# A change to a kernel

A Trainium2 kernel in raw Bass. Each change is traced through the code before it is run; then its result is given, and at the end why.

## The inputs

The reference program's inputs, by name, type and shape:

~~~text
L0_attn_x: float32 [2, 1024, 128]
L0_attn_Wq: float32 [128, 128]
L0_attn_Wk: float32 [128, 128]
L0_attn_Wv: float32 [128, 128]
L0_attn_Wp: float32 [128, 128]
L0_attn_bp: float32 [128]
L0_attn_conv_w: float32 [128, 3]
L0_attn_conv_b: float32 [128]
L0_ffn_ln_gamma: float32 [128]
L0_ffn_ln_beta: float32 [128]
L0_ffn_fc1_q: int32 [128, 512]
L0_ffn_fc1_scales: float32 [1, 512]
L0_ffn_fc1_bias: float32 [512]
L0_ffn_fc2_q: int32 [512, 128]
L0_ffn_fc2_scales: float32 [4, 128]
L0_ffn_fc2_bias: float32 [128]
L1_attn_w_qkv: float32 [128, 384]
L1_attn_w_proj: float32 [128, 128]
L1_ffn_router_w: float32 [16, 128]
L1_ffn_Wg: float32 [16, 128, 64]
L1_ffn_Wu: float32 [16, 128, 64]
L1_ffn_Wd: float32 [16, 64, 128]
L1_ffn_Sg: float32 [128, 256]
L1_ffn_Su: float32 [128, 256]
L1_ffn_Sd: float32 [256, 128]
L1_ffn_shared_gate_w: float32 [128, 1]
~~~

## The kernel

This version passes the check below. Parts that the changes do not touch are left out, as marked.

~~~python
import concourse.bass as bass
from concourse import mybir
from contextlib import ExitStack
F32 = mybir.dt.float32
F32R = mybir.dt.float32r
BF16 = mybir.dt.bfloat16
I32 = mybir.dt.int32
U32 = mybir.dt.uint32
ALU = mybir.AluOpType
ACT = mybir.ActivationFunctionType
AX = mybir.AxisListType
P = 128
D = 128
B, S = 2, 1024
TILES = B * S // P
CT = 4
CW = CT * P
NC = TILES // CT
H, HD = 16, 8
F = 512
FB = F // P
E_, FE, FS = 16, 64, 256
NU = E_ * FE // P + FS // P
NR = E_ + 1
EPS = 1e-5
TB = S // P
G, GH = 4, 4
SL = 32
SCALE = HD ** -0.5
FFN0, LIN, FFN1, MOE0, CAUSAL, MOE1 = range(6)
FFNS = (FFN0, FFN1)
MOES = (MOE0, MOE1)
W_Q, W_KV, W_QKV, W_R, W_END = 0, 128, 384, 768, 786
C_ID, C_MA, C_MB, C_BM, C_HS, C_IO, C_COS, C_SIN, C_SEL = 0, 128, 256, 384, 512, 528, 544, 608, 672
C_END = C_SEL + NU * P
S_S1, S_B1, S_GA, S_BE, S_CW, S_CB, S_END = 0, 4, 8, 9, 10, 13, 14
R_B2, R_BP, R_S2, R_END = 0, 128, 256, 768
B_BLOCKS = [(c, j) for c in range(2) for j in range(4 * c + 4)]
A_BLOCKS = [(3, 0), (2, 0), (1, 0), (0, 0), (4, 0), (5, 0), (6, 0), (7, 0), (7, 1), (6, 1), (5, 1), (4, 1)]
NBLK = len(B_BLOCKS)
STEPS = B * G
def schedule():
    at = {}
    def put(engine, s, k, stage, *args):
        s, k = s + k // NBLK, k % NBLK
        at.setdefault((engine, s, k), []).append((stage, *args))
    for t in range(TB + 1):
        for engine in ("pe", "act"):
# ... lines 49 to 53 left out
    for s in range(-1, STEPS + 1):
        if s + 1 < STEPS:
# ... lines 56 to 62 stand in the diff
                if last:
                    continue
# ... lines 65 to 67 left out
                if s % G == G - 1:
# ... lines 69 to 71 left out
                    put("dve", s, k + 6, "update", 4 * CAUSAL + 2 * (s // G) + c)
    for L, k in ((18, 4), (19, 8)):
# ... lines 74 to 81 stand in the diff
    for L, k in ((20, 7), (21, 10)):
        put("dve", 4, k, "moments", L)
        put("pool", 4, k, "norm", L)
        put("dve", 4, k + 2, "norm", L)
    for engine in ("pe", "act", "dve"):
        put(engine, 7, 2, "ln", 20)
    put("pe", 7, 4, "route", 20)
    for engine in ("dve", "act"):
        put(engine, 7, 5, "route", 20)
    put("dve", 7, 6, "weigh", 20)
    for engine in ("pe", "act"):
# ... lines 93 to 95 left out
def macaron(nc, x_in, wa_in, wp_in, gw_in, uw_in, dw_in, q1_in, q2_in, small_in, rows_in, const_in, out):
    ctx = ExitStack()
    with ctx:
        def sb(name, shape, dt=F32):
            return ctx.enter_context(nc.sbuf_tensor(name, shape, dt))
        def sem(name):
            return ctx.enter_context(nc.semaphore(name))
        x = sb("x", [P, TILES, D])
        uh = sb("uh", [P, TILES * P], F32R)
        ul = sb("ul", [P, TILES * P], F32R)
        stats = sb("stats", [P, CT, 6])
        mv = sb("mv", [P, 2, CT, 2])
        rs = sb("rs", [P, 2, 3, CT])
# ... lines 109 to 114 left out
        wp = sb("wp", [P, 2, P])
        late = sb("late", [P, 2 * 2 * H * SL], F32R)
        w1h, w1l = late[:, 0:F], late[:, F:2 * F]
        stg = late[:, :].rearrange("p (r h n) -> p r h n", r=2, h=2 * H)
        gh = sb("gh", [P, NU * P], F32R)
        gl = sb("gl", [P, NU * P], F32R)
        vh = sb("vh", [P, NU * P], F32R)
        vl = sb("vl", [P, NU * P], F32R)
# ... lines 123 to 128 stand in the diff
        identb = sb("identb", [P, P], BF16)
        mask_kq = sb("mask_kq", [P, P], BF16)
# ... lines 131 to 133 left out
        rope = sb("rope", [P, 2, TB, HD])
        sel = sb("sel", [3 * NR, NU, P], BF16)
        VX = 2 * TB * H * (HD + 1)
        arena = sb("arena", [P, 2 * GH * CW + VX])
        work = sb("work", [P, 8 * CW])
# ... lines 139 to 145 stand in the diff
        ysb = work[:, o:o + 2 * CW].rearrange("p (r n) -> p r n", r=2); o += 2 * CW
        ytok = work[:, o:o + TB * D].rearrange("p (t d) -> p t d", t=TB); o += TB * D
        ra = work[:, o:o + 2 * D].rearrange("p (h d) -> p h d", d=HD); o += 2 * D
        rb = work[:, o:o + 2 * D].rearrange("p (h d) -> p h d", d=HD); o += 2 * D
# ... lines 150 to 165 left out
        qta = sb("qta", [P, G + 2, S], F32R)
        kt = sb("kt", [P, G + 2, S], F32R)
        kza = [sb(f"kza{i}", [P, GH, CW], F32R) for i in range(3)]
        qtb = sb("qtb", [P, 2, S], F32R)
        stm = sb("stm", [P, 2, CT, GH, SL], F32R)
        raw_a = arena[:, 0:W_END]
        raw_c = arena[:, 1024:1024 + C_END]
        raw_g = arena[:, 3072:3072 + NU * P]
        raw_u = arena[:, 4352:4352 + NU * P]
        rows = arena[:, 5632:5632 + R_END]
        raw_q = work[:, 0:2 * F].bitcast(I32).rearrange("p (a n) -> p a n", a=2)
        w1f = work[:, 2 * F:3 * F]
        PADS = S + 2
        uf = arena[:, 0:2 * PADS].rearrange("p (b t) -> p b t", b=B)
        o = 2 * PADS
        qf = arena[:, o:o + S]; o += S
        kf = arena[:, o:o + S].rearrange("p (t d) -> p t d", t=TB); o += S
# ... lines 183 to 191 stand in the diff
        den = work[:, o:o + 4 * H].rearrange("p (r e h) -> p r e h", r=2, e=2); o += 4 * H
        rden = work[:, o:o + 4 * H].rearrange("p (r e h) -> p r e h", r=2, e=2)
        pb = arena[:, 0:2 * GH * CW].rearrange("p (r h n) -> p r h n", r=2, h=GH)
        va = arena[:, 2 * GH * CW:].rearrange("p (b t h d) -> p b t h d", b=B, t=TB, h=H)
        bank = [ctx.enter_context(nc.psum_tensor(f"bank{i}", [P, CW], F32)) for i in range(8)]
        T, ACC = bank[0], bank[7]
        x_loaded = [sem(f"x_loaded{c}") for c in range(NC)]
# ... lines 199 to 204 stand in the diff
        stats_ready, rstd_ready, norm_ready, xadd_ready = (
            sem("stats_ready"), sem("rstd_ready"), sem("norm_ready"), sem("xadd_ready"))
        ub_ready = sem("ub_ready")
        ln_t, ft_ready, split_ready = sem("ln_t"), sem("ft_ready"), sem("split_ready")
        lg_ready = sem("lg_ready")
        x_ready, acc_ready = sem("x_ready"), sem("acc_ready")
        dch, pch, ach = sem("dve_chain"), sem("pool_chain"), sem("act_chain")
        y_full, h_ready = sem("y_full"), sem("h_ready")
        g_full, sg_ready, hm_ready = sem("g_full"), sem("sg_ready"), sem("hm_ready")
        down_done = sem("down_done")
# ... lines 215 to 217 left out
        kv_full, ek_ready, kv_ready = sem("kv_full"), sem("ek_ready"), sem("kv_ready")
        s_full, kx_ready, o_full, yt_ready, yt_full, mix_ready = (
            sem("s_full"), sem("kx_ready"), sem("o_full"), sem("yt_ready"), sem("yt_full"), sem("mix_ready"))
        qkv_full, qkv_ready, stg_hi, stg_lo, v_ready = (
            sem("qkv_full"), sem("qkv_ready"), sem("stg_hi"), sem("stg_lo"), sem("v_ready"))
        stg_clear, kz_clear, kz_ready = sem("stg_clear"), sem("kz_clear"), sem("kz_ready")
        kt_full, kt_ready = sem("kt_full"), sem("kt_ready")
        a_full, a_free = sem("a_full"), sem("a_free")
        stm_ready, mx_full, qtb_ready = sem("stm_ready"), sem("mx_full"), sem("qtb_ready")
# ... lines 227 to 237 left out
        def slot(b, g):
            return (g + 2) % G if b == 0 else g + 2
# ... lines 240 to 243 left out
        def tok(c):
            return slice(c * CW, (c + 1) * CW)
# ... lines 246 to 263 left out
        def _(pool):
            chain = [0]
            def link(ins):
                chain[0] += 1
                ins.then_inc(pch, 1)
                pool.wait_ge(pch, chain[0])
            def rstd(L):
                r = L % 2
                pool.wait_ge(stats_ready, L + 1)
                var = mv[:, r, :, 1]
                r1, r2, r3 = (rs[:, r, n, :] for n in range(3))
                t = rtmp[:, r, :]
                link(pool.tensor_scalar(t, var, EPS, None, ALU.add))
# ... lines 277 to 292 stand in the diff
                if L // 4 in FFNS:
# ... lines 294 to 299 stand in the diff
                pool.tensor_copy(va[:, b, i, :, 0:HD],
                                 qkv[:, n % 2, 2 * D:].rearrange("p (h d) -> p h d", h=H)).then_inc(v_ready, 1)
                pool.wait_ge(v_ready, n + 1)
            def alone(s, half):
                b, g = divmod(s, G)
                n = GH * (2 * s + half)
                pool.wait_ge(kt_ready, 2 * (TB * b + CT * (half + 1)))
                pool.wait_ge(v_ready, TB)
                pool.wait_ge(kz_ready, n)
                if s >= 2:
                    pool.wait_ge(b_full, ((s - 2) * NBLK + (12 if half else 8)) * GH)
                for h in range(GH):
                    r = slice(h * SL, (h + 1) * SL)
                    pool.tensor_copy(kz(s, h, half)[r, :], kt[r, slot(b, g), tok(half)].bitcast(F32))\
# ... lines 314 to 329 stand in the diff
            pool.tensor_copy(mask_kq[:, :], raw_c[:, C_MB:C_MB + P])
# ... lines 331 to 346 stand in the diff
                    pool.wait_ge(x_ready, 4 * LIN + 4)
                    pool.memset(va[:, :, :, :, HD:HD + 1], 1.0)
                    pool.wait_ge(x_ready, 4 * FFN1 + 4)
                    link(pool.memset(stg[:, :, :, :].bitcast(F32), 0.0))
# ... lines 351 to 356 stand in the diff
                if i == 1:
                    rstd(19)
            alone(1, 0)
            alone(1, 1)
            for s in range(-1, STEPS):
                for k in range(NBLK):
# ... lines 363 to 368 stand in the diff
                            rstd(todo[1])
                            pool.wait_ge(rstd_ready, todo[1] + 1)
# ... lines 371 to 373 left out
        def _(act):
            chain = [0]
            def link(ins):
                chain[0] += 1
                ins.then_inc(ach, 1)
                act.wait_ge(ach, chain[0])
            act.dma_start(small[:, :], small_in).then_inc(small_loaded, 16)
            act.dma_start(rows, rows_in.to_broadcast([P, R_END])).then_inc(small_loaded, 16)
            act.dma_start(raw_c, const_in).then_inc(c_loaded, 16)
            act.dma_start(raw_a, wa_in).then_inc(a_loaded, 16)
            act.dma_start(wp[:, :, :].rearrange("p a n -> p (a n)"), wp_in).then_inc(a_loaded, 16)
            def ln(L):
                p, c = divmod(L, 4)
                act.wait_ge(ln_t, L + 1)
                if L >= 1:
                    act.wait_ge(split_ready, L)
                dst = ft[:, :]
# ... lines 391 to 397 stand in the diff
                                         scale=small[:, S_GA:S_GA + 1])
# ... lines 399 to 404 stand in the diff
                    act.wait_ge(y_full, m + 1)
                    if m >= 4:
                        act.wait_ge(down_done, m - 3)
                    act.activation(hbuf[:, m % 4, :], bank[1 + m % 4][:, :], ACT.Silu,
                                   bias=small[:, S_B1 + k:S_B1 + k + 1],
                                   scale=small[:, S_S1 + k:S_S1 + k + 1]).then_inc(h_ready, 1)
# ... lines 411 to 414 left out
            def linear(b):
# ... lines 416 to 418 left out
                for c in range(2):
                    n = 2 * b + c
                    act.wait_ge(q_full, n + 1)
                    if b:
                        act.wait_ge(kv_ready, 4)
                    act.activation(relu[:, c, :], bank[1 + c][:, :], ACT.Relu)
                    act.activation(expo[:, c, :], bank[1 + c][:, :], ACT.Exp).then_inc(eq_ready, 1)
                for t in range(4):
                    n = 4 * b + t
                    act.wait_ge(kv_full, n + 1)
                    act.wait_ge(qf_ready, 2 * b + t + 1) if t < 2 else act.wait_ge(kv_ready, n - 1)
                    kp = bank[3 + t][:, :].rearrange("p (t n) -> p t n", t=2)[:, :, 0:D]
# ... lines 431 to 437 stand in the diff
            def weights(r):
                act.wait_ge(cw_full, r + 1)
                act.activation(cwt[:, r % 2, :], T[0:3 * NR, 0:CW // 2].bitcast(BF16), ACT.Copy)\
                    .then_inc(cwt_ready, 1)
            def moe(p):
                r0 = 4 if p == MOE1 else 0
# ... lines 444 to 459 left out
            def qkv_out(b, i):
                n = TB * b + i
                act.wait_ge(qkv_full, n + 1)
                if n >= 2:
                    act.wait_ge(stg_lo, n - 1)
                    act.wait_ge(v_ready, n - 1)
                src = bank[6 + n % 2] if b == 0 else T
                act.activation(qkv[:, n % 2, :], src[:, 0:3 * D], ACT.Copy).then_inc(qkv_ready, 1)
            def parts(b, i, which):
                n = 2 * (TB * b + i) + which
                act.wait_ge(kt_full, n + 1)
# ... lines 471 to 476 stand in the diff
                    act.wait_ge(kz_clear, 1)
                for h in range(GH):
# ... lines 479 to 481 left out
            def causal():
# ... lines 483 to 492 left out
                for s in range(-1, STEPS):
                    for k, (c, j) in enumerate(B_BLOCKS):
                        if s >= 0:
                            blk = s * NBLK + k
                            w = min(CW, CW * (c + 1) - j * P)
                            for h in range(GH):
# ... lines 499 to 502 left out
                                act.activation(pb[:, blk % 2, h, 0:w], bank[1 + n % 3][:, 0:w], ACT.Exp,
                                               scale=SCALE).then_inc(p_ready, 1)
                        for todo in HOOKS.get(("act", s, k), []):
                            if todo[0] == "ln":
                                ln(todo[1])
                            if todo[0] == "qkv":
# ... lines 509 to 514 stand in the diff
                                final(*todo[1:])
                            if todo[0] == "route":
# ... lines 517 to 521 left out
            def yraw(s, c):
# ... lines 523 to 526 left out
                act.activation(ysb[:, n % 2, :], bank[6 + n % 2][:, :], ACT.Copy).then_inc(ysb_ready, 1)
            def final(b, c):
                f = 2 * b + c
                act.wait_ge(fin_full, f + 1)
                if f >= 1:
                    act.wait_ge(*acc_done(4 * CAUSAL + f - 1))
# ... lines 533 to 548 stand in the diff
            moe(MOE1)
        @block.vector
        def _(dve):
            chain = [0]
            def link(ins):
                chain[0] += 1
                ins.then_inc(dch, 1)
                dve.wait_ge(dch, chain[0])
# ... lines 557 to 569 left out
            def norm(L):
# ... lines 571 to 576 left out
                for t in range(CT):
# ... lines 578 to 591 stand in the diff
                src = ft[:, :]
                if p == LIN:
                    src = uf[:, c // 2, 1 + (c % 2) * CW:1 + (c % 2 + 1) * CW]
                if L in (20, 21):
                    dve.wait_ge(b_full, 7 * NBLK * GH)
                link(dve.tensor_copy(uh[:, tok(c)], src))
                dve.tensor_tensor(ul[:, tok(c)], src, uh[:, tok(c)].bitcast(F32), ALU.subtract)\
                    .then_inc(split_ready, 1)
            def update(L, scale, acc=ACC):
                c = L % 4
                dve.wait_ge(*acc_done(L))
                if L < 12:
                    dve.wait_ge(xadd_ready, L + 1)
                xc = x[:, c * CT:(c + 1) * CT, :]
                dve.scalar_tensor_tensor(out=xc, in0=acc[:, :].rearrange("p (t d) -> p t d", t=CT), scalar=scale,
                                         in1=xc, op0=ALU.mult, op1=ALU.add).then_inc(x_ready, 1)
# ... lines 608 to 618 left out
            def linear(b):
# ... lines 620 to 623 left out
                for c in range(2):
                    n = 2 * b + c
                    dve.wait_ge(eq_ready, n + 1)
                    dve.scalar_tensor_tensor(out=qf[:, tok(c)], in0=expo[:, c, :], scalar=1.0, in1=relu[:, c, :],
                                             op0=ALU.min, op1=ALU.add).then_inc(qf_ready, 1)
                moments(4 * LIN + 2 * b + 3)
# ... lines 630 to 653 stand in the diff
                    dve.wait_ge(o_full, n + 1)
                    ov = bank[2 + t][:, :].rearrange("p (t n) -> p t n", t=2)
                    link(dve.tensor_scalar(den[:, t % 2, :, :], ov[:, :, P:P + H], 1e-6, None, ALU.max))
                    link(dve.reciprocal(rden[:, t % 2, :, :], den[:, t % 2, :, :]))
                    if t >= 2:
                        dve.wait_ge(yt_full, n - 1)
                    for e in range(2):
                        ins = dve.tensor_tensor(
                            yt[:, t % 2, e, :].rearrange("p (h d) -> p h d", h=H),
# ... lines 663 to 682 stand in the diff
                    dve.wait_ge(cs_ready, r)
                lv = T[:, 0:CT * 32].rearrange("p (t n) -> p t n", t=CT)
                dve.tensor_copy(dd[:, 1, :], lv[:, :, E_])
                dve.tensor_copy(lg[:, :, :], lv[:, :, 0:NR + 1]).then_inc(lg_ready, 1)
# ... lines 687 to 739 left out
            def tile(b, i):
                n = TB * b + i
                dve.wait_ge(qkv_ready, n + 1)
                dve.wait_ge(stg_clear, 1)
                if n >= 1:
                    dve.wait_ge(stg_lo, n)
                s = stg[:, n % 2, :, :]
                qk = qkv[:, n % 2, 0:2 * D].rearrange("p (h d) -> p h d", d=HD)
                cos = rope[:, 0, i, :].unsqueeze(1).to_broadcast([P, 2 * H, HD])
                dve.tensor_tensor(ra[:, :, :], qk, cos, ALU.mult)
                hh = HD // 2
                for a in range(2):
                    src = slice((1 - a) * hh, (2 - a) * hh)
                    dst = slice(a * hh, (a + 1) * hh)
                    sin = rope[:, 1, i, dst].unsqueeze(1).to_broadcast([P, 2 * H, hh])
                    ins = dve.tensor_tensor(rb[:, :, dst], qk[:, :, src], sin, ALU.mult)
                link(ins)
                link(dve.tensor_tensor(ra[:, :, :], ra[:, :, :], rb[:, :, :], ALU.add))
                if n >= 2:
                    dve.wait_ge(kt_full, 2 * n - 2)
                dve.tensor_copy(s[:, 0:H, 0:2 * HD].rearrange("p h (a d) -> p h a d", a=2),
                                ra[:, 0:H, :].unsqueeze(2).to_broadcast([P, H, 2, HD]))
                dve.tensor_copy(s[:, H:, 0:3 * HD].rearrange("p h (a d) -> p h a d", a=3)[:, :, 0:3:2, :],
                                ra[:, H:, :].unsqueeze(2).to_broadcast([P, H, 2, HD])).then_inc(stg_hi, 1)
                dve.wait_ge(stg_hi, n + 1)
                sf = s.bitcast(F32)
                dve.tensor_tensor(s[:, 0:H, 2 * HD:3 * HD], ra[:, 0:H, :], sf[:, 0:H, 0:HD], ALU.subtract)
                dve.tensor_tensor(s[:, H:, HD:2 * HD], ra[:, H:, :], sf[:, H:, 0:HD], ALU.subtract)\
                    .then_inc(stg_lo, 1)
            def maxima(s, k):
                i, half = A_BLOCKS[k]
                w = min(CW, (i + 1) * P - half * CW)
                for h in range(GH):
                    n = (s * NBLK + k) * GH + h
                    dve.wait_ge(a_full, n + 1)
                    src = bank[4 + n % 2][:, 0:w]
                    dst = mx[:, i, h, half:half + 1]
                    if i * P < half * CW + w:
                        ins = dve.tensor_tensor_reduce(out=src, in0=src, in1=mask_qk[:, CW - w:], scale=1.0,
                                                       scalar=-3e38, op0=ALU.add, op1=ALU.max, accum_out=dst)
                    else:
                        ins = dve.tensor_reduce(dst, src, AX.X, ALU.max)
                    ins.then_inc(a_free, 1)
                    if h == 1:
# ... lines 784 to 791 stand in the diff
                        update(todo[1], 1.0, T)
# ... lines 793 to 796 left out
            def negate(s, half):
# ... lines 798 to 800 left out
                dve.wait_ge(a_free, s * NBLK * GH + (4 if half == 0 else NBLK) * GH)
# ... lines 802 to 805 left out
                if n >= 2:
                    dve.wait_ge(mx_full, n - 1)
                    dve.wait_ge(stm_ready, n - 1)
                st = stm[:, half, :, :, :]
                link(dve.tensor_scalar(st[:, :, :, 3 * HD], m, -1.0, None, ALU.mult))
# ... lines 811 to 822 stand in the diff
                dve.wait_ge(yo_full, n + 1)
# ... lines 824 to 829 left out
                dst = ytok[:, c * CT:(c + 1) * CT, g * GH * HD:(g + 1) * GH * HD]
# ... lines 831 to 833 left out
            def causal():
# ... lines 835 to 848 left out
                for s in range(-1, STEPS):
                    for k in range(CT if s < 0 else 0, NBLK):
# ... lines 851 to 854 left out
                        for todo in HOOKS.get(("dve", s, k), []):
                            if todo[0] == "ln":
                                split(todo[1])
                            if todo[0] == "moments":
# ... lines 859 to 866 stand in the diff
                update(4 * CAUSAL + 3, 1.0, T)
                moments(22)
            dve.wait_ge(q_loaded, 32)
            dve.tensor_scalar(w1f[:, :], raw_q[:, 0, :], -128.0, None, ALU.add).then_inc(w1_ready, 1)
# ... lines 871 to 874 left out
            dve.tensor_tensor(w1l[:, :], w1f[:, :], w1h[:, :].bitcast(F32), ALU.subtract).then_inc(w2_ready, 1)
            dve.wait_ge(small_loaded, 32)
            dve.scalar_tensor_tensor(out=w2[:, :, :].rearrange("p k n -> p (k n)"), in0=raw_q[:, 1, :], scalar=-128.0,
                                     in1=rows[:, R_S2:R_S2 + F], op0=ALU.add, op1=ALU.mult).then_inc(w2_ready, 1)
            split(0)
            norm(1)
# ... lines 881 to 890 stand in the diff
            moe(MOE0)
# ... lines 892 to 894 left out
        def _(pe):
# ... lines 896 to 900 left out
            def mm3(dst, ah, al, bh, bl, start=True, stop=True):
                pe.matmul(dst, ah, bl, start=start, stop=False)
                pe.matmul(dst, al, bh, start=False, stop=False)
                return pe.matmul(dst, ah, bh, start=False, stop=stop)
            def ln(L):
                pe.wait_ge(norm_ready, L + 1)
                t_take(ft_ready, L + 1)
                for t in range(CT):
                    ins = pe.transpose(T[:, t * P:(t + 1) * P], hn[:, L % 2, t, :], ident[:, :])
                ins.then_inc(ln_t, 1)
            def acc_take(L):
                if L:
                    pe.wait_ge(x_ready, L)
# ... lines 914 to 941 left out
            def linear(b):
# ... lines 943 to 948 left out
                for c in range(2):
                    mm3(bank[1 + c][:, :], wh[:, W_Q:W_Q + P], wl[:, W_Q:W_Q + P],
                        uh[:, tok(2 * b + c)], ul[:, tok(2 * b + c)]).then_inc(q_full, 1)
# ... lines 952 to 959 left out
                for i in range(TB):
# ... lines 961 to 966 stand in the diff
                    for e in range(2):
# ... lines 968 to 971 left out
                for t in range(4):
                    pe.wait_ge(yt_ready, 4 * b + t + 1)
                    if t >= 2:
                        pe.wait_ge(mix_ready, 4 * b + t - 1)
# ... lines 976 to 978 left out
                    ins.then_inc(yt_full, 1)
# ... lines 980 to 999 stand in the diff
                c = L % 4
# ... lines 1001 to 1005 left out
            def weights(r):
                pe.wait_ge(cs_ready, r + 1)
                t_take(cwt_ready, r + 1)
                tb = T[0:3 * NR, 0:CW // 2].bitcast(BF16)
                for t in range(CT):
                    ins = pe.transpose(tb[:, t * P:(t + 1) * P], cs[:, t, :, :].rearrange("p a n -> p (a n)"),
                                       identb[:, :])
                ins.then_inc(cw_full, 1)
            def moe(p):
                r0 = 4 if p == MOE1 else 0
                m0 = NC * NU if p == MOE1 else 0
                if p == MOE1:
                    pe.wait_ge(p_ready, STEPS * NBLK * GH)
# ... lines 1019 to 1041 stand in the diff
                            ln(L + 1)
                        if c < 3 and u == 4:
# ... lines 1044 to 1068 left out
            def parts(b, i, which):
# ... lines 1070 to 1084 left out
                ins.then_inc(kt_full, 1)
            def maxima(s, half):
# ... lines 1087 to 1096 stand in the diff
                b, g = divmod(s, G)
                w = min(CW, CW * (c + 1) - j * P)
                pe.wait_ge(p_ready, GH * (blk + 1))
                pe.wait_ge(v_ready, TB * (b + 1))
# ... lines 1101 to 1129 left out
            def causal():
# ... lines 1131 to 1175 left out
                for s in range(-1, STEPS):
                    for k in range(CT if s < 0 else 0, NBLK):
# ... lines 1178 to 1193 left out
                        for todo in HOOKS.get(("pe", s, k), []):
# ... lines 1195 to 1210 left out
                            if todo[0] == "weights":
                                weights(4)
                sums(STEPS * NBLK - 1)
# ... lines 1214 to 1224 stand in the diff
            moe(MOE0)
            causal()
# ... lines 1227 to 1237 left out
    half = HD // 2
# ... lines 1239 to 1250 left out
def kernel(**inputs):
# ... lines 1252 to 1282 left out
    args = [nc.dram_tensor(n, a.shape, mb.dt.from_np(a.dtype), kind="ExternalInput").ap() for n, a in arrays.items()]
# ... lines 1284 to 1287 left out
~~~

## The check

Each version is built for the chip and then run in the instruction-level simulator with its race detector on. The run must end, and the outputs must be finite and agree with the reference within bounds. A version can fail by a data race, a semaphore race, a deadlock, NaN or inf, wrong values, a read of memory that it has not written, or a refusal by the build. The simulator fills memory that was never written with NaN and refuses most reads of bytes that still belong to an earlier tile. The race detector takes semaphore waits and drains, with what follows from them, as order. Queue order serves between TensorE's matmuls and transposes, except in the row-tile case below; on another engine it does not order a compute instruction's write after an earlier compute instruction's read, whatever the distance. It also counts as data races, when nothing orders them, two engines on one PSUM bank and 32-partition quadrant, reads included; two matmuls from different row tiles of one tiling mode into one bank and quadrant; and two Pool instructions in which different Q7 cores both read or both write the same 16 partitions, the cores being counted from each operand's start partition. A wait on an engine's compute instruction covers its earlier compute instructions. Most reads of SBUF or PSUM bytes last written under another tensor's name are refused, padding included.

## Change 1, to the kernel above

~~~diff
--- before.py
+++ after.py
@@ -56,7 +56,7 @@
             for half, k in ((0, 4), (1, 12)):
                 put("dve", s, k, "negate", s + 1, half)
                 put("pe", s, k + 1, "max", s + 1, half)
-                put("dve", s, k + 2, "add", s + 1, half)
+                put("act", s, k + 1, "max", s + 1, half)
         if 0 <= s < STEPS:
             for c, k in ((0, 5), (1, 13)):
                 last = s == STEPS - 1 and c == 1
@@ -74,8 +74,7 @@
         for engine in ("pe", "act", "dve"):
             put(engine, -1, k, "ln", L)
     for t in range(TB):
-        for engine in ("dve", "pool"):
-            put(engine, 1, 3 * t + 1, "rope", 1, t)
+        put("pool", 1, 3 * t, "rope", 1, t)
     for s in range(2, STEPS):
         put("pool", s - 2, 7, "alone", s, 0)
         put("pool", s - 2, 15 if s == G else 11, "alone", s, 1)
@@ -123,6 +122,7 @@
         dw = sb("dw", [P, NU, D])
         small = sb("small", [P, S_END])
         bprow = sb("bprow", [P, D])
+        own = sb("own", [P, 2, 2, CT])
         b2q = sb("b2q", [P, D])
         identr = sb("identr", [P, P], F32R)
         ident = identr[:, :].bitcast(F32)
@@ -139,7 +139,6 @@
         hbuf = work[:, 0:4 * CW].rearrange("p (r n) -> p r n", r=4)
         sg = work[:, 4 * CW:6 * CW].rearrange("p (r n) -> p r n", r=2)
         su = work[:, 6 * CW:8 * CW].rearrange("p (r n) -> p r n", r=2)
-        ub = work[:, 4 * CW:5 * CW].rearrange("p (t d) -> p t d", t=CT)
         w2 = work[:, 5 * CW:6 * CW].rearrange("p (k d) -> p k d", k=FB)
         o = CW
         qkv = work[:, o:o + 6 * D].rearrange("p (r n) -> p r n", r=2); o += 6 * D
@@ -183,9 +182,9 @@
         vx = arena[:, o:o + TB * (D + 1)].rearrange("p (t d) -> p t d", t=TB); o += TB * (D + 1)
         relu = arena[:, o:o + 2 * CW].rearrange("p (r n) -> p r n", r=2); o += 2 * CW
         assert o <= 2 * GH * CW + VX
-        loc = work[:, 6 * CW:6 * CW + S]
+        mix = work[:, 6 * CW:6 * CW + S]
+        wpc = work[:, 4 * CW:4 * CW + 3 * P].rearrange("p (w d) -> p w d", w=3)
         yt = work[:, 0:4 * D].rearrange("p (r t d) -> p r t d", r=2, t=2)
-        mix = loc
         expo = work[:, CW:3 * CW].rearrange("p (r n) -> p r n", r=2)
         o = CW + S
         kx = work[:, o:o + P + H]; o += P + H
@@ -199,6 +198,8 @@
         q_loaded, small_loaded, a_loaded = sem("q_loaded"), sem("small_loaded"), sem("a_loaded")
         c_loaded, g_loaded = sem("c_loaded"), sem("g_loaded")
         dw_loaded, stored = sem("dw_loaded"), sem("stored")
+        rows_ready, borders = sem("rows_ready"), sem("borders")
+        ident_ready = sem("ident_ready")
         consts, w1_ready, w1_hi, w2_ready, prep = (
             sem("consts"), sem("w1_ready"), sem("w1_hi"), sem("w2_ready"), sem("prep"))
         hi_ready = sem("hi_ready")
@@ -277,16 +278,18 @@
                 p = pool.tensor_tensor(r1, t, nhalf[:, :], ALU.pow)
                 if L // 4 not in FFNS:
                     p.then_inc(rstd_ready, 1)
-                    if L // 4 == LIN:
-                        xadd(L, bprow[:, :])
                     return
                 link(p)
                 link(pool.tensor_tensor(t, r1, r1, ALU.mult))
                 link(pool.tensor_tensor(t, t, var, ALU.mult))
                 link(pool.tensor_scalar(t, t, EPS, None, ALU.add))
                 link(pool.tensor_tensor(r2, t, nhalf[:, :], ALU.pow))
+                if L >= 2:
+                    pool.wait_ge(ub_ready, L - 1 if L < 4 else L - 5)
+                pool.tensor_scalar(own[:, r, 0, :], r1, 0.5, 1.0, ALU.mult, ALU.add)
+                link(pool.tensor_tensor(t, r1, mv[:, r, :, 0], ALU.mult))
+                pool.tensor_scalar(own[:, r, 1, :], t, -0.5, None, ALU.mult)
                 pool.tensor_tensor(r3, r1, r2, ALU.mult).then_inc(rstd_ready, 1)
-                xadd(L, b2q[:, :])
             def xadd(L, row):
                 c = L % 4
                 pool.wait_ge(norm_ready, L + 1)
@@ -294,6 +297,33 @@
                     pool.wait_ge(ub_ready, L % 4 + 1 + (4 if L // 4 == FFN1 else 0))
                 xc = x[:, c * CT:(c + 1) * CT, :]
                 pool.tensor_tensor(xc, xc, row.unsqueeze(1).to_broadcast([P, CT, D]), ALU.add).then_inc(xadd_ready, 1)
+            def rotate(i):
+                n = TB + i
+                pool.wait_ge(qkv_ready, n + 1)
+                pool.wait_ge(stg_lo, n)
+                s = stg[:, n % 2, :, :]
+                qk = qkv[:, n % 2, 0:2 * D].rearrange("p (h d) -> p h d", d=HD)
+                pool.tensor_tensor(ra[:, :, :], qk, rope[:, 0, i, :].unsqueeze(1).to_broadcast([P, 2 * H, HD]),
+                                   ALU.mult)
+                hh = HD // 2
+                for a in range(2):
+                    src = slice((1 - a) * hh, (2 - a) * hh)
+                    dst = slice(a * hh, (a + 1) * hh)
+                    sin = rope[:, 1, i, dst].unsqueeze(1).to_broadcast([P, 2 * H, hh])
+                    ins = pool.tensor_tensor(rb[:, :, dst], qk[:, :, src], sin, ALU.mult)
+                link(ins)
+                link(pool.tensor_tensor(ra[:, :, :], ra[:, :, :], rb[:, :, :], ALU.add))
+                pool.wait_ge(kt_full, 2 * n - 2)
+                pool.tensor_copy(s[:, 0:H, 0:2 * HD].rearrange("p h (a d) -> p h a d", a=2),
+                                 ra[:, 0:H, :].unsqueeze(2).to_broadcast([P, H, 2, HD]))
+                pool.tensor_copy(s[:, H:, 0:3 * HD].rearrange("p h (a d) -> p h a d", a=3)[:, :, 0:3:2, :],
+                                 ra[:, H:, :].unsqueeze(2).to_broadcast([P, H, 2, HD])).then_inc(stg_hi, 1)
+                pool.wait_ge(stg_hi, n + 1)
+                sf = s.bitcast(F32)
+                pool.tensor_tensor(s[:, 0:H, 2 * HD:3 * HD], ra[:, 0:H, :], sf[:, 0:H, 0:HD], ALU.subtract)
+                pool.tensor_tensor(s[:, H:, HD:2 * HD], ra[:, H:, :], sf[:, H:, 0:HD], ALU.subtract)\
+                    .then_inc(stg_lo, 1)
+                pool.wait_ge(stg_lo, n + 1)
             def tile(b, i):
                 n = TB * b + i
                 pool.wait_ge(qkv_ready, n + 1)
@@ -314,16 +344,15 @@
                         .then_inc(kz_ready, 1)
                     pool.wait_ge(kz_ready, n + h + 1)
             pool.memset(nhalf[:, :], -0.5)
-            pool.memset(stm[:, :, :, :, :].bitcast(F32), 0.0)
-            for z in kza:
-                pool.memset(z[:, :, :].bitcast(F32), 0.0)
-            pool.wait_ge(c_loaded, 16)
-            pool.tensor_copy(identr[:, :], raw_c[:, C_ID:C_ID + P]).then_inc(consts, 1)
+            rstd(0)
             pool.wait_ge(small_loaded, 32)
             pool.tensor_scalar(b2q[:, :], rows[:, R_B2:R_B2 + D], 0.25, None, ALU.mult)
-            pool.tensor_copy(bprow[:, :], rows[:, R_BP:R_BP + D]).then_inc(consts, 1)
-            rstd(0)
+            pool.tensor_copy(bprow[:, :], rows[:, R_BP:R_BP + D]).then_inc(rows_ready, 1)
+            pool.wait_ge(rows_ready, 1)
+            xadd(0, b2q[:, :])
             rstd(1)
+            xadd(1, b2q[:, :])
+            pool.wait_ge(c_loaded, 16)
             pool.tensor_copy(identb[:, :], raw_c[:, C_ID:C_ID + P])
             pool.memset(mask_qk[:, 0:CW - P], 0.0)
             pool.tensor_copy(mask_qk[:, CW - P:], raw_c[:, C_MA:C_MA + P])
@@ -331,16 +360,16 @@
             pool.tensor_copy(bmask[:, :], raw_c[:, C_BM:C_BM + P + H])
             pool.tensor_copy(iota[:, :], raw_c[:, C_IO:C_IO + E_])
             pool.tensor_copy(rope[:, :, :, :], raw_c[:, C_COS:C_COS + 2 * TB * HD]
-                             .rearrange("p (a t d) -> p a t d", a=2, t=TB))
-            pool.tensor_copy(sel[:, :, :], raw_c[0:3 * NR, C_SEL:C_END].rearrange("p (u n) -> p u n", u=NU))\
-                .then_inc(consts, 1)
+                             .rearrange("p (a t d) -> p a t d", a=2, t=TB)).then_inc(consts, 1)
             def low(part, hi, lo, raw, last=False):
                 pool.wait_ge(hi_ready, part)
                 pool.tensor_tensor(lo, raw, hi.bitcast(F32), ALU.subtract).then_inc(prep, 1)
+            rstd(2)
+            xadd(2, b2q[:, :])
             low(1, wh[:, :], wl[:, :], raw_a)
-            rstd(2)
+            rstd(3)
+            xadd(3, b2q[:, :])
             low(2, gh[:, :], gl[:, :], raw_g)
-            rstd(3)
             low(3, vh[:, :], vl[:, :], raw_u)
             for L in range(4, 20):
                 if L == 16:
@@ -351,6 +380,12 @@
                     pool.memset(stg[:, :, H:, 3 * HD:3 * HD + 2].bitcast(F32), 1.0).then_inc(stg_clear, 1)
                 if L < 18:
                     rstd(L)
+                    if L < 12:
+                        xadd(L, (bprow if L // 4 == LIN else b2q)[:, :])
+                if L == 10:
+                    pool.memset(stm[:, :, :, :, :].bitcast(F32), 0.0)
+                    for z in kza:
+                        pool.memset(z[:, :, :].bitcast(F32), 0.0)
             rstd(18)
             for i in range(TB):
                 tile(0, i)
@@ -363,6 +398,7 @@
                     for todo in HOOKS.get(("pool", s, k), []):
                         if todo[0] == "rope":
                             tile(*todo[1:])
+                            rotate(todo[2])
                         if todo[0] == "alone":
                             alone(*todo[1:])
                         if todo[0] == "norm":
@@ -391,7 +427,7 @@
                 if p == LIN:
                     dst = uf[:, c // 2, 1 + (c % 2) * CW:1 + (c % 2 + 1) * CW]
                     act.wait_ge(prep, 3)
-                    act.wait_ge(consts, 3)
+                    act.wait_ge(consts, 2)
                     act.wait_ge(w2_ready, 2)
                 if p in FFNS:
                     ins = act.activation(dst, T[:, :], ACT.Identity, bias=small[:, S_BE:S_BE + 1],
@@ -399,6 +435,13 @@
                 else:
                     ins = act.activation(dst, T[:, :], ACT.Copy)
                 ins.then_inc(ft_ready, 1)
+                if p in FFNS:
+                    r = L % 2
+                    for t in range(CT):
+                        xt = x[:, c * CT + t, :]
+                        ins = act.activation(xt, xt, ACT.Identity, bias=own[:, r, 1, t:t + 1],
+                                             scale=own[:, r, 0, t:t + 1])
+                    ins.then_inc(ub_ready, 1)
             def ffn(p):
                 for n in range(NC * FB):
                     k, m = n % FB, n + (16 if p == FFN1 else 0)
@@ -431,7 +474,17 @@
                     n0 = relu[:, t % 2, 0:2 * D].rearrange("p (t n) -> p t n", t=2)
                     n1 = expo[:, t % 2, 0:2 * D].rearrange("p (t n) -> p t n", t=2)
                     act.activation(n0, kp, ACT.Relu)
-                    act.activation(n1, kp, ACT.Exp).then_inc(ek_ready, 1)
+                    act.activation(n1, kp, ACT.Exp)
+                    act.activation(vx[:, 2 * t:2 * t + 2, 0:D],
+                                   bank[3 + t][:, :].rearrange("p (t n) -> p t n", t=2)[:, :, D:2 * D], ACT.Copy)\
+                        .then_inc(ek_ready, 1)
+                if b == 1:
+                    ln(8)
+                for t in range(4):
+                    n = 4 * b + t
+                    act.wait_ge(yt_full, n + 1)
+                    act.activation(mix[:, t * 2 * P:(t + 1) * 2 * P], bank[(6, 1)[t % 2]][:, 0:256], ACT.Identity,
+                                   bias=small[:, S_CB:S_CB + 1], scale=1.0).then_inc(mix_ready, 1)
             def route(r):
                 act.wait_ge(dd_ready, r + 1)
                 act.activation(th[:, :, :], dd[:, :, :], ACT.Tanh, scale=0.5).then_inc(th_ready, 1)
@@ -471,6 +524,9 @@
                 src = bank[3] if b == 0 and which else T
                 act.activation((kt, qta)[which][:, 2 * b:2 * b + G, i * P:(i + 1) * P],
                                src[:, :].rearrange("p (g t) -> p g t", g=G), ACT.Copy).then_inc(kt_ready, 1)
+            def maxima(s, half):
+                act.wait_ge(mx_full, 2 * s + half + 1)
+                act.activation(qtb[:, s % 2, tok(half)], T[:, :], ACT.Copy).then_inc(qtb_ready, 1)
             def alone(half):
                 act.wait_ge(kt_ready, 2 * CT * (half + 1))
                 if half:
@@ -509,6 +565,8 @@
                                 qkv_out(*todo[1:])
                             if todo[0] == "parts":
                                 parts(*todo[1:])
+                            if todo[0] == "max":
+                                maxima(*todo[1:])
                             if todo[0] == "yraw":
                                 yraw(*todo[1:])
                             if todo[0] == "final":
@@ -533,16 +591,19 @@
                 act.activation(hbuf[:, 0, :], T[:, :], ACT.Copy).then_inc(fin_ready, 1)
             act.wait_ge(w1_ready, 1)
             act.activation(w1h[:, :], w1f[:, :], ACT.Copy).then_inc(w1_hi, 1)
+            act.wait_ge(c_loaded, 16)
+            act.activation(identr[:, :], raw_c[:, C_ID:C_ID + P], ACT.Copy).then_inc(ident_ready, 1)
             ln(0)
             act.wait_ge(a_loaded, 32)
             act.activation(wh[:, :], raw_a, ACT.Copy).then_inc(hi_ready, 1)
             act.wait_ge(g_loaded, 32)
             act.activation(gh[:, :], raw_g, ACT.Copy).then_inc(hi_ready, 1)
             act.activation(vh[:, :], raw_u, ACT.Copy).then_inc(hi_ready, 1)
+            act.activation(sel[:, :, :], raw_c[0:3 * NR, C_SEL:C_END].rearrange("p (u n) -> p u n", u=NU), ACT.Copy)\
+                .then_inc(consts, 1)
             ffn(FFN0)
             linear(0)
             linear(1)
-            ln(8)
             ffn(FFN1)
             moe(MOE0)
             causal()
@@ -578,14 +639,6 @@
                     ins = dve.tensor_scalar(hn[:, r, t, :], x[:, c * CT + t, :], mv[:, r, t, 0:1],
                                             rs[:, r, 2 if p in FFNS else 0, t:t + 1], ALU.subtract, ALU.mult)
                 ins.then_inc(norm_ready, 1)
-                if p in FFNS:
-                    for t in range(CT):
-                        ins = dve.tensor_scalar(ub[:, t, :], x[:, c * CT + t, :], mv[:, r, t, 0:1],
-                                                rs[:, r, 0, t:t + 1], ALU.subtract, ALU.mult)
-                    link(ins)
-                    xc = x[:, c * CT:(c + 1) * CT, :]
-                    dve.scalar_tensor_tensor(out=xc, in0=ub[:, :, :], scalar=0.5, in1=xc,
-                                             op0=ALU.mult, op1=ALU.add).then_inc(ub_ready, 1)
             def split(L):
                 p, c = divmod(L, 4)
                 dve.wait_ge(ft_ready, L + 1)
@@ -630,24 +683,17 @@
                 for t in range(4):
                     n = 4 * b + t
                     dve.wait_ge(ek_ready, n + 1)
-                    kvp = bank[3 + t][:, :].rearrange("p (t n) -> p t n", t=2)
                     n0 = relu[:, t % 2, 0:2 * D].rearrange("p (t n) -> p t n", t=2)
                     n1 = expo[:, t % 2, 0:2 * D].rearrange("p (t n) -> p t n", t=2)
                     dve.scalar_tensor_tensor(out=kf[:, 2 * t:2 * t + 2, :], in0=n1, scalar=1.0, in1=n0,
-                                             op0=ALU.min, op1=ALU.add)
-                    dve.tensor_copy(vx[:, 2 * t:2 * t + 2, 0:D], kvp[:, :, D:2 * D]).then_inc(kv_ready, 1)
-                u = uf[:, b, :]
-                link(dve.tensor_scalar(loc, u[:, 0:S], small[:, S_CW:S_CW + 1], small[:, S_CB:S_CB + 1],
-                                       ALU.mult, ALU.add))
-                for w in range(1, 3):
-                    link(dve.scalar_tensor_tensor(out=loc, in0=u[:, w:w + S],
-                                                  scalar=small[:, S_CW + w:S_CW + w + 1], in1=loc,
-                                                  op0=ALU.mult, op1=ALU.add))
+                                             op0=ALU.min, op1=ALU.add).then_inc(kv_ready, 1)
                 dve.wait_ge(s_full, b + 1)
                 sv = bank[1]
                 dve.tensor_tensor(kx[:, 0:P], sv[:, 0:P], bmask[:, 0:P], ALU.mult)
                 dve.tensor_scalar(kx[:, P:P + H], bmask[:, P:P + H], sv[:, P:P + 1], None, ALU.mult)\
                     .then_inc(kx_ready, 1)
+                if b == 1:
+                    split(8)
                 norm(4 * LIN + 2 * b + 3)
                 for t in range(4):
                     n = 4 * b + t
@@ -663,20 +709,10 @@
                             ov[:, e, 0:P].rearrange("p (h d) -> p h d", h=H),
                             rden[:, t % 2, e, :].unsqueeze(2).to_broadcast([P, H, HD]), ALU.mult)
                     ins.then_inc(yt_ready, 1)
-                    if t >= 1:
-                        add_local(b, t - 1)
-                add_local(b, 3)
+                    if t == 2:
+                        update(4 * LIN + 2 * b, 1.0)
+                update(4 * LIN + 2 * b + 1, 1.0)
                 moments(4 * LIN + 2 * b + 4)
-                if b == 1:
-                    split(8)
-            def add_local(b, t):
-                n = 4 * b + t
-                dve.wait_ge(yt_full, n + 1)
-                cols = slice(t * 2 * P, (t + 1) * 2 * P)
-                dve.tensor_tensor(mix[:, cols], bank[(6, 1)[t % 2]][:, 0:256], loc[:, cols], ALU.add)\
-                    .then_inc(mix_ready, 1)
-                if t % 2:
-                    update(4 * LIN + 2 * b + t // 2, 1.0)
             def route(r):
                 dve.wait_ge(lg_full, r + 1)
                 if r >= 1:
@@ -784,8 +820,6 @@
                         drains(s - 1, k)
             def drains(s, k):
                 for todo in HOOKS.get(("dve", s, k), []):
-                    if todo[0] == "add":
-                        add_max(*todo[1:])
                     if todo[0] == "yout":
                         yout(*todo[1:])
                     if todo[0] == "update":
@@ -811,12 +845,6 @@
                 dve.scalar_tensor_tensor(out=st[:, :, :, 3 * HD + 1], in0=m, scalar=-1.0,
                                          in1=st[:, :, :, 3 * HD].bitcast(F32), op0=ALU.mult, op1=ALU.subtract)\
                     .then_inc(stm_ready, 1)
-            def add_max(s, half):
-                n = 2 * s + half
-                b, g = divmod(s, G)
-                dve.wait_ge(mx_full, n + 1)
-                dve.tensor_tensor(qtb[:, s % 2, tok(half)], T[:, :], qta[:, slot(b, g), tok(half)].bitcast(F32), ALU.add)\
-                    .then_inc(qtb_ready, 1)
             def yout(s, c):
                 n = 2 * s + c
                 b, g = divmod(s, G)
@@ -859,8 +887,6 @@
                                 moments(todo[1])
                             if todo[0] == "norm":
                                 norm(todo[1])
-                            if todo[0] == "rope":
-                                tile(*todo[1:])
                             if todo[0] == "negate":
                                 negate(*todo[1:])
                 yout(STEPS - 1, 1)
@@ -881,10 +907,13 @@
             moments(2)
             ffn(FFN0)
             dve.wait_ge(prep, 3)
-            dve.wait_ge(consts, 3)
+            dve.wait_ge(consts, 2)
             dve.memset(uf[:, :, 0:1], 0.0)
             dve.memset(uf[:, :, S + 1:S + 2], 0.0)
-            link(dve.memset(vx[:, :, D:D + 1], 1.0))
+            dve.wait_ge(a_loaded, 32)
+            for w in range(3):
+                dve.tensor_scalar(wpc[:, w, :], wp[:, 0, :], small[:, S_CW + w:S_CW + w + 1], None, ALU.mult)
+            dve.memset(vx[:, :, D:D + 1], 1.0).then_inc(borders, 1)
             linear(0)
             linear(1)
             ffn(FFN1)
@@ -961,6 +990,9 @@
                     pe.wait_ge(kv_ready, 4 * b + i // 2 + 1)
                     ins = pe.matmul(bank[1][:, 0:D + 1], kf[:, i, :], vx[:, i, :], start=(i == 0), stop=(i == TB - 1))
                 ins.then_inc(s_full, 1)
+                local(b, 0)
+                if b == 1:
+                    ln(8)
                 pe.wait_ge(kx_ready, b + 1)
                 pe.wait_ge(qf_ready, 2 * b + 2)
                 for t in range(4):
@@ -980,20 +1012,23 @@
                     if t >= 1:
                         project(b, t - 1)
                 project(b, 3)
-                if b == 1:
-                    ln(8)
+            def local(b, c):
+                acc_take(4 * LIN + 2 * b + c)
+                pe.wait_ge(borders, 1)
+                for i in range(CT * c, CT * (c + 1)):
+                    for w in range(3):
+                        pe.matmul(ACC[:, i % CT * P:(i % CT + 1) * P], uf[:, b, w + i * P:w + (i + 1) * P], wpc[:, w, :],
+                                  start=(i % CT == 0 and w == 0), stop=False, skip_group_check=True)
             def project(b, t):
                 pe.wait_ge(mix_ready, 4 * b + t + 1)
-                pe.wait_ge(a_loaded, 32)
-                L = 4 * LIN + 2 * b + t // 2
-                if t % 2 == 0:
-                    acc_take(L)
                 for e in range(2):
                     i = 2 * t + e
                     ins = pe.matmul(ACC[:, (i % 4) * P:(i % 4 + 1) * P], mix[:, i * P:(i + 1) * P], wp[:, 0, :],
-                                    start=True, stop=True)
+                                    start=False, stop=True, skip_group_check=True)
                 if t % 2:
                     ins.then_inc(acc_ready, 1)
+                if t == 1:
+                    local(b, 1)
             def route(L, r):
                 pe.wait_ge(split_ready, L + 1)
                 t_take(lg_ready, r + 1)
@@ -1019,23 +1054,32 @@
                     pe.wait_ge(ysb_ready, 2 * STEPS)
                     pe.wait_ge(a_free, STEPS * NBLK * GH)
                 if p == MOE0:
-                    weights(r0)
                     pe.wait_ge(h_ready, 2 * NC * FB)
                     pe.wait_ge(prep, 3)
                     pe.wait_ge(dw_loaded, 16)
+                def gate_up(n):
+                    c, u = divmod(n, NU)
+                    m = m0 + n
+                    if u == 0:
+                        pe.wait_ge(split_ready, 4 * p + c + 1)
+                    if n >= 2:
+                        pe.wait_ge(hm_ready, m - 1)
+                    f = slice(u * P, (u + 1) * P)
+                    mm3(bank[1 + m % 2][:, :], gh[:, f], gl[:, f], uh[:, tok(c)], ul[:, tok(c)])
+                    mm3(bank[3 + m % 2][:, :], vh[:, f], vl[:, f], uh[:, tok(c)], ul[:, tok(c)])
+                gate_up(0)
+                gate_up(1)
+                if p == MOE0:
+                    weights(r0)
                 for n in range(NC * NU + 2):
                     if n < NC * NU:
                         c, u = divmod(n, NU)
                         m = m0 + n
                         L = 4 * p + c
+                        if n >= 2:
+                            gate_up(n)
                         if u == 0:
-                            pe.wait_ge(split_ready, L + 1)
                             pe.wait_ge(cwt_ready, r0 + c + 1)
-                        if n >= 2:
-                            pe.wait_ge(hm_ready, m - 1)
-                        f = slice(u * P, (u + 1) * P)
-                        mm3(bank[1 + m % 2][:, :], gh[:, f], gl[:, f], uh[:, tok(c)], ul[:, tok(c)])
-                        mm3(bank[3 + m % 2][:, :], vh[:, f], vl[:, f], uh[:, tok(c)], ul[:, tok(c)])
                         pe.matmul(bank[5 + m % 2][:, :], sel[:, u, :], cwt[:, (r0 + c) % 2, :], start=True, stop=True)\
                             .then_inc(g_full, 1)
                         if u == 1 and L + 1 < 24:
@@ -1087,10 +1131,12 @@
                 n = 2 * s + half
                 pe.wait_ge(stm_ready, n + 1)
                 t_take(qtb_ready, n + 1)
+                b, g = divmod(s, G)
                 for t in range(CT):
-                    ins = pe.transpose(T[:, t * P:(t + 1) * P].bitcast(F32R),
-                                       stm[:, half, t, :, :].rearrange("p h d -> p (h d)"), identr[:, :])
-                ins.then_inc(mx_full, 1)
+                    pe.matmul(T[:, t * P:(t + 1) * P], stm[:, half, t, :, :].rearrange("p h d -> p (h d)"),
+                              identr[:, :], start=(t == 0), stop=False, skip_group_check=True)
+                pe.matmul(T[:, :], identr[:, :], qta[:, slot(b, g), tok(half)], start=False, stop=True,
+                          skip_group_check=True).then_inc(mx_full, 1)
             def sums(blk):
                 s, k = divmod(blk, NBLK)
                 c, j = B_BLOCKS[k]
@@ -1214,11 +1260,11 @@
                 yout(STEPS - 1, 1)
                 final(1, 1)
                 project_out(1, 1)
-            pe.wait_ge(consts, 1)
+            pe.wait_ge(ident_ready, 1)
             ln(0)
             pe.wait_ge(w2_ready, 2)
             ffn(FFN0)
-            pe.wait_ge(consts, 3)
+            pe.wait_ge(consts, 2)
             linear(0)
             linear(1)
             ffn(FFN1)
~~~

### Trace

1. The diff, hunk by hunk.
- Schedule: "max" hook for ACT replaces the DVE "add"; "rope" goes to Pool only, at k = 3t.
- New SBUF `own`; `ub` removed; `loc` becomes `mix`; `wpc` at `work[4*CW:4*CW+384]`.
- New semaphores `rows_ready`, `borders`, `ident_ready`.
- Pool `rstd`: computes `own`, with new `ub_ready` waits; `xadd` is called outside it. New `rotate`.
- Pool prologue: `rstd(0)` moves to the front; `identr` leaves; the `stm` and `kza` memsets move to L = 10; `sel` leaves.
- ACT: in-place `x` update, `vx` copy, `mix` copy, `ln(8)` inside `linear(1)`, `maxima`, `identr` and `sel` copies.
- DVE: the `ub` block, the convolution, `add_local`, `add_max` and rope are removed; `wpc` is built.
- PE: `local` accumulates into ACC; `project` continues that group; `gate_up` is split out; `maxima` becomes matmuls into T.

2. `own` ring. `rstd(L)` waits for `ub_ready` at `L - 1 if L < 4 else L - 5`. L=2 waits 1 (ln(0) has finished with slot 0); L=3 waits 2. L=8 waits 3, and slot 0's last user, L=2, gives the third increment. L=11 waits 6, which is L=9. The `own` writes precede the `r3` increment on Pool, and that reaches ACT through `rstd_ready`, `norm_ready` and `ln_t`. The ring is correctly sized.

3. In-place `x` on ACT. Could it overtake DVE's read in `norm`? `ln` waits for `ln_t`, which PE raises after `norm_ready`, attached to the last `hn` write. `xadd` then waits for `ub_ready` L%4+1 (+4 for FFN1). The algebra x·(1+0.5·r1) − 0.5·r1·mean equals the removed expression. Closed.

4. Pool prologue and the waits that went with the old order. The old sequence was `pool.wait_ge(small_loaded, 32)`, `b2q`, `bprow`, `rstd(0)`. The new one is `nhalf`, `rstd(0)`, then `pool.wait_ge(small_loaded, 32)`. Who depended on that order? `small` and `rows` arrive by the DMAs `act.dma_start(small[:, :], small_in).then_inc(small_loaded, 16)` and the next one.

In `ln(0)`, ACT reads `bias=small[:, S_BE:S_BE + 1]` and `scale=small[:, S_GA:S_GA + 1]`. ACT's own waits before it are `w1_ready` 1, the new `c_loaded` 16, and `ln_t` 1. None is `small_loaded`; issuing the DMA from ACT does not make its completion precede a later ACT instruction.

5. Can another chain carry `small_loaded` to `ln(0)`?
- `w1_ready` comes from DVE after `q_loaded` only.
- `ln_t` 1 comes from PE, which waits for `ident_ready` (ACT, after `c_loaded`) and `norm_ready` 1.
- `norm_ready` 1 comes from DVE's `norm(0)`. DVE prints `w1_ready`, four omitted lines, `w1l`, `small_loaded` 32, `w2`, `split(0)`, `norm(1)`. `split(0)` needs `ft_ready` 1, which `ln(0)` itself raises. The printed run from the wait to `split(0)` holds no norm, so `norm(0)` stands above DVE's `small_loaded` wait.
- `norm(0)` needs `rstd_ready` 1, which Pool now raises before its own `small_loaded` wait. Formerly this was the link that closed the read.
- `w2_ready` is awaited by PE only after `ln(0)`.

Does `c_loaded` cover `small`? It belongs to a different, later DMA on the same queue. The Trainium skill's DMA page says completion is not FIFO per issuing engine, and that a later DMA's full count says nothing about an earlier one's other engines. The read of `small` is therefore unordered with its DMA write. `norm`'s opening lines are left out; no printed line supplies the wait. For L=1, `rstd(1)` follows Pool's wait, so only `ln(0)` is exposed.

6. Prologue cycles. Pool's `xadd(0)` waits for `norm_ready` 1 and `ub_ready` 1; ACT reaches `ln(0)` after `w1_ready` and `c_loaded`, with nothing needed from Pool beyond `rstd(0)`. No cycle. `consts` now totals 2, one from Pool and one from ACT; every wait on it asks for 2, so neither increment alone meets it. `sel` precedes its increment.

7. Linear phase. `local(0,0)` takes ACC at `x_ready` 4. Its first matmul has start and clears the bank; later columns overwrite, then accumulate, as the skill's PSUM page describes for disjoint columns. `project(0,0)` and `project(0,1)` add with start=False. `local(0,1)` waits for `x_ready` 5, which DVE's `update(4)` raises after the t=2 `yt_ready`; PE has already raised the matching `acc_ready`. No cycle. `wpc` ends at 4·CW+384, below `w2` at 5·CW; `kx`, `den` and `rden` end at 3·CW+144+128. `vx` copies precede `ek_ready`, hence `kv_ready`. `mix` for b=1 follows `yt_full` 5, after PE's `project(0,3)`.

8. `ln(8)` in `linear(1)`. PE follows `s_full`, ACT follows its four kv copies, and DVE splits after `kx_ready`. `kx` is raised before `split(8)`, so PE can proceed. Consistent.

9. `rotate`. For n=8 it waits for `stg_lo` 8, `kt_full` 14. `link` separates `rb`, `ra` and the staging copies; waits on `stg_hi` and `stg_lo` close the rest. Hooks run from (1,0) to (2,9), while `alone(4,1)` stands at (3,3) and needs all eight tiles. No Pool self-wait ahead of its producer.

10. `maxima`. T gets four F32R matmuls, then an identity matmul adding `qta`; ACT copies after `mx_full`. PE's earlier reads of `qtb[s%2]` belong to step s−2 and precede `mx_full`. `gate_up(0)` and `gate_up(1)` move ahead of `weights`; `g_full` still follows both.

11. Forecast: the fault met first is the ACT read of `small` in `ln(0)`, unordered with the DMA that writes it, because `rstd(0)` moved above the only wait that reached ACT. The data may well have landed in time, so a report by the race detector is more likely than NaN. The remaining doubt is the omitted head of `norm`, and whether the detector orders DMAs of one queue.

Verdict before the run: it fails with a data race (chance of passing: 24 in 100).

### Result

The version passed the check.

## Why change 1 passed

A near version deadlocked:

~~~text
DeadlockException: Deadlock detected!
simulate(): machine quiescent with 32 timeline(s) still parked — deadlock:
  core 0 I-222: parked on SemWait { wait: SyncWait { sync_type: semaphore, id: 124, ant_name: Some("ub_ready"), wait_mode: sem_ge_imm, wait_value: Some(5), wait_reg: None }, receive_overhead_ns: 35 }
  core 0 I-2623: parked on SemWait { wait: SyncWait { sync_type: semaphore, id: 121, ant_name: Some("rstd_ready"), wait_mode: sem_ge_imm, wait_value: Some(10), wait_reg: None }, receive_overhead_ns: 11 }
[cut]
~~~

From that version to this one:

~~~diff
--- before.py
+++ after.py
@@ -479,4 +479,6 @@
                                    bank[3 + t][:, :].rearrange("p (t n) -> p t n", t=2)[:, :, D:2 * D], ACT.Copy)\
                         .then_inc(ek_ready, 1)
+                if b == 1:
+                    ln(8)
                 for t in range(4):
                     n = 4 * b + t
@@ -603,5 +605,4 @@
             linear(0)
             linear(1)
-            ln(8)
             ffn(FFN1)
             moe(MOE0)
@@ -692,4 +693,6 @@
                 dve.tensor_scalar(kx[:, P:P + H], bmask[:, P:P + H], sv[:, P:P + 1], None, ALU.mult)\
                     .then_inc(kx_ready, 1)
+                if b == 1:
+                    split(8)
                 norm(4 * LIN + 2 * b + 3)
                 for t in range(4):
@@ -711,6 +714,4 @@
                 update(4 * LIN + 2 * b + 1, 1.0)
                 moments(4 * LIN + 2 * b + 4)
-                if b == 1:
-                    split(8)
             def route(r):
                 dve.wait_ge(lg_full, r + 1)
@@ -991,4 +992,6 @@
                 ins.then_inc(s_full, 1)
                 local(b, 0)
+                if b == 1:
+                    ln(8)
                 pe.wait_ge(kx_ready, b + 1)
                 pe.wait_ge(qf_ready, 2 * b + 2)
@@ -1010,6 +1013,4 @@
                         project(b, t - 1)
                 project(b, 3)
-                if b == 1:
-                    ln(8)
             def local(b, c):
                 acc_take(4 * LIN + 2 * b + c)
~~~

The place most likely to break is the new dependency of Pool on ACT during `linear(1)`. `xadd(8)` waits for `ub_ready` L%4+1+4 = 5. FFN0 gives four increments, so the fifth comes from `ln(8)`'s in-place update on ACT. Pool runs `rstd(8)`, `xadd(8)`, then `rstd(9)`, the tenth `rstd_ready`. DVE's `norm(4 * LIN + 2 * b + 3)` is `norm(9)` for b = 1, and stands before the loop that raises `yt_ready`.

In the near version ACT reached `ln(8)` only after `linear(1)`, whose `mix` loop waits for `yt_full`. PE likewise transposed for `ln(8)` only after `project(b, 3)`. The ring was ACT `ln(8)`, `yt_full`, `yt_ready`, `norm(9)`, `rstd(9)`, `xadd(8)`, and `ln(8)` again. The message prints two of its waits: `ub_ready` at 5 (likely Pool in `xadd(8)`) and `rstd_ready` at 10 (likely DVE in `norm(9)`).

Here `if b == 1: ln(8)` stands before the `yt_full` waits on ACT and before `kx_ready` on PE, so nothing in it needs `norm(9)`. Moving `split(8)` breaks no link of this ring; that move alone was not run. The rule, in-order waits forming a ring, comes from the code and the message.

The trace in hindsight. Step 5 went wrong. It read the skill's DMA page too widely: the page's example that says nothing of the other engines is a later DMA that runs on one engine, after an earlier one on 16. The stated check says "The race detector takes semaphore waits and drains, with what follows from them, as order". ACT issues `small` before `raw_c` on the same queue and waits `c_loaded` 16 before `ln(0)`, so if the load of `raw_c` runs on every engine that moves `small`, that wait likely covers `small` for the checker. The skill page does not contradict this for the chip: each engine's semaphore increment lands after that engine's earlier writes, and the load into the 128 partitions of `raw_c` runs on all 16 engines if `const_in`, whose shape is not printed, has 128 rows too.

Step 8 visited the decisive place and closed it with "Consistent", which is true, but it named only PE, ACT and DVE and left out Pool. Step 3 had quoted `ub_ready` +4 without asking what Pool holds back while it waits: `xadd(8)` precedes `rstd(9)`, which `norm(9)` inside `linear(1)` needs. Step 6 looked for cycles in the prologue only.

To carry over. When an in-order engine gains a wait on another engine's later phase, list what it issues after that wait and check whether that phase needs it. Judge DMA order by the checker's stated rule and by the chip's separately.
